# A change to a kernel

A Trainium2 kernel in Tile. Each change is traced through the code before it is run; then its result is given, and at the end why.

## The inputs

From the reference program:

~~~python
kernel_name = 'mk_adaln_ffn_d2_seqx_r8_230b3b'
~~~

The reference program's inputs, by name, type and shape:

~~~text
x: float32 [8, 256, 128]
itok_B_0_2: int32 [8]
itok_B_0_8: int32 [8]
L0_cond_W1: float32 [128, 32]
L0_cond_b1: float32 [32]
L0_cond_v: float32 [32]
L0_ffn_gate_weight: float32 [8, 128]
L0_ffn_w1: float32 [8, 512, 128]
L0_ffn_b1: float32 [8, 512]
L0_ffn_w2: float32 [8, 128, 512]
L0_ffn_b2: float32 [8, 128]
L1_cond_W1: float32 [10, 128, 32]
L1_cond_b1: float32 [10, 32]
L1_cond_W2: float32 [10, 32, 128]
L1_cond_b2: float32 [10, 128]
L1_cond_gamma: float32 [10, 128]
L1_cond_beta: float32 [10, 128]
L1_ffn_gate_w: float32 [128, 8]
L1_ffn_w1: float32 [8, 128, 512]
L1_ffn_b1: float32 [8, 512]
L1_ffn_w2: float32 [8, 512, 128]
L1_ffn_b2: float32 [8, 128]
L1_ffn_gamma: float32 [128]
L1_ffn_beta: float32 [128]
~~~

## The kernel

This version passes the check below. Parts that the changes do not touch are left out, as marked.

~~~python
import itertools
from collections import deque
from contextlib import ExitStack
import concourse.bass as bass
import concourse.tile as tile
from concourse import mybir
from concourse.masks import make_identity
from concourse._compat import with_exitstack
F32 = mybir.dt.float32
I32 = mybir.dt.int32
BF16 = mybir.dt.bfloat16
AF = mybir.ActivationFunctionType
ALU = mybir.AluOpType
AX = mybir.AxisListType
SYNC = mybir.DependencyInfo(mybir.DependencyClass.Sync, mybir.DependencyReason.DATA)
SP, PE, DVE = mybir.EngineType.SP, mybir.EngineType.PE, mybir.EngineType.DVE
ACT, POOL = mybir.EngineType.Activation, mybir.EngineType.Pool
PSUM = bass.MemoryType.PSUM
DRAM = bass.MemoryType.DRAM
B, S, D = 8, 256, 128
P = 128
NT = B * S // P
NG = 4
GT = NT // NG
GN = GT * P
UNITS = [(0, 0, 4), (1, 0, 4), (2, 0, 4), (3, 0, 2), (3, 2, 2)]
NU = len(UNITS)
SLOTS = {2: 17, 3: 21, 4: 39}
E, HC = 8, 4
A = 32
LANE = 64
NL = 10
KTH = 4 * 128 * 6 - 1
NEG = -1.0e30
LN_EPS = 1.0e-5
NSCR = 15
RCAP = NT * P
ROWS = E * RCAP
ROW_BITS = 15
RW = D + 2
NSLOT = SLOTS[NU - 1]
SURE = 36
EARLY = 6
SETTLED = max(SLOTS[NU - 2] + E, 4 * EARLY + E - 1)
NOWHERE = 1 << 20
SEARCH = 16
SEARCH_GAP = 3
CHAIN_GAP = 5
GATES_GAP = 16
DRAIN = 4
LEAD = 5
PRIMED = 3
AHEAD = 2
# ... lines 54 to 60 left out
C_LG = C_B21 + E
C_LB = C_LG + 1
NCOL = C_LB + 1
XW = D + E + 1
def halves(u):
    g, o, nt = UNITS[u]
    b = (g * GT + o) // 2
    return (b, b + 1) if nt == GT else (b, b)
@with_exitstack
def tile_adaln_ffn_d2(ctx: ExitStack, tc: tile.TileContext, x, ptype, lang, cols, b1v,
# ... lines 71 to 73 left out
    const = ctx.enter_context(tc.tile_pool(name="const", bufs=1))
    first = ctx.enter_context(tc.tile_pool(name="first", bufs=E))
    keep = ctx.enter_context(tc.tile_pool(name="keep", bufs=NG))
    work = ctx.enter_context(tc.tile_pool(name="work", bufs=2))
    small = ctx.enter_context(tc.tile_pool(name="small", bufs=4))
    dram = ctx.enter_context(tc.tile_pool(name="dram", bufs=1, space=DRAM))
    psb = ctx.enter_context(tc.tile_pool(name="psb", bufs=4, space=PSUM))
    psy = ctx.enter_context(tc.tile_pool(name="psy", bufs=2, space=PSUM))
    pss = ctx.enter_context(tc.tile_pool(name="pss", bufs=2, space=PSUM))
    xg, xp = [], []
    for g in range(NG):
        xg.append(keep.tile([P, GT, XW], F32, tag="xg", name=f"xg{g}"))
        xp.append(work.tile([P, 2, S], F32, tag="scr", name=f"xp{g}", bufs=NSCR))
    ptb = const.tile([P, B], I32, name="ptb")
    lgi = const.tile([P, B], I32, name="lgi")
    col = const.tile([P, NCOL], F32, name="col")
    bva = const.tile([A, 2], F32, name="bva")
    ident = const.tile([P, P], F32, name="ident")
    beginning = ExitStack()
    beginning.enter_context(tc.manual_schedule(engines={PE, DVE, ACT, POOL}))
    ones = const.tile([P, P], F32, name="ones")
    nc.vector.memset(ones, 1.0)
    make_identity(nc, ident)
    used = const.tile([P, E], F32, name="used")
    nc.vector.memset(used, 0.0)
    nc.gpsimd.dma_start(out=bva, in_=b1v)
    nc.gpsimd.dma_start(out=col, in_=cols)
    nc.gpsimd.dma_start(out=ptb, in_=ptype.partition_broadcast(P))
    for g in range(NG):
        for i, queue in enumerate((nc.sync, nc.scalar)):
            queue.dma_start(out=xp[g][:, i, :], in_=xv[g, i].rearrange("p u d -> p (u d)"))
    nc.sync.dma_start(out=lgi, in_=lang.partition_broadcast(P))
    for g in range(NG):
        for i in range(2):
            nc.sync.dma_start(out=xg[g][:, 2 * i:2 * i + 2, :D], in_=xv[g, i])
    w10s, w20s = [], []
    for e in range(E):
        t = first.tile([P, HC * P], F32, tag="w1", name=f"w10_{e}")
        nc.sync.dma_start(out=t, in_=w10[e])
        w10s.append(t)
        t = first.tile([P, HC, D], F32, tag="w2", name=f"w20_{e}")
        nc.sync.dma_start(out=t, in_=w20[e])
        w20s.append(t)
    for g in range(NG):
        nc.gpsimd.memset(xg[g][:, :, XW - 1:], 1.0)
    of_tile = const.tile([P, 2, 2], F32, name="of_tile")
# ... lines 120 to 123 left out
    hide = work.tile([P, HC, GN], F32, tag="hT", name="hide")[:, :3, :]
    nc.vector.memset(hide, 0.0)
    for i, (sign, keeps) in enumerate(((-1, ALU.is_ge), (1, ALU.is_ge), (1, ALU.not_equal))):
        nc.gpsimd.affine_select(out=hide[:, i, :], in_=hide[:, i, :],
                                pattern=[[sign, 2], [-sign, 2], [-2 * sign, P]], compare_op=keeps, fill=NEG,
                                base=0, channel_multiplier=2 * sign)
    at_home = const.tile([P, B], F32, name="at_home")
    nc.gpsimd.memset(at_home, NEG)
    nc.gpsimd.affine_select(out=at_home, in_=at_home, pattern=[[-A, NG], [-1, 2]], compare_op=ALU.is_equal, fill=0.0,
                            base=0, channel_multiplier=1)
    jrow = const.tile([P, 2], F32, name="jrow")
    nc.gpsimd.iota(jrow, pattern=[[1, 2]], base=0, channel_multiplier=2,
                   allow_small_or_imprecise_dtypes=True)
    ptf = const.tile([P, B], F32, name="ptf")
    nc.gpsimd.tensor_copy(ptf, ptb)
    e0 = const.tile([P, B], F32, name="e0")
    nc.gpsimd.tensor_scalar(e0, ptf, 0.0, None, ALU.is_equal)
    e1 = const.tile([P, B], F32, name="e1")
    nc.gpsimd.tensor_scalar(e1, ptf, 1.0, None, ALU.is_equal)
    kind = const.tile([P, B], I32, name="kind")
    nc.gpsimd.tensor_scalar(ptf, e0, -2.0, 2.0, ALU.mult, ALU.add)
    nc.gpsimd.tensor_tensor(ptf, ptf, e1, ALU.subtract)
    nc.gpsimd.tensor_copy(kind, ptf)
    lws, las, lgs = [], [], []
    langs = [nc.values_load(lgi[0:1, b:b + 1], engines=(SP,), min_val=0, max_val=NL - 1,
                            skip_runtime_bounds_check_because="a language's number") for b in range(B)]
    for u, (g, o, nt) in enumerate(UNITS):
        la = const.tile([LANE + A + 1, D + 1], F32, name=f"lw2_{u}")
        las.append(la)
        for i, b in enumerate(halves(u)):
            if nt == GT or not i:
                t = const.tile([P, A], F32, name=f"lw1_{b}")
                nc.sync.dma_start(out=t, in_=lw1[bass.ds(langs[b] * P, P), :])
                lws.append(t)
            nc.sync.dma_start(out=la[i * LANE:i * LANE + A + 1, :], in_=lw2[bass.ds(langs[b] * (A + 1), A + 1), :])
            if nt == GT or not i:
                t = const.tile([P, 2 * D], F32, name=f"lgb_{b}")
                nc.sync.dma_start(out=t, in_=lgb[bass.ds(langs[b], 1), :].rearrange("o w -> (o w)").partition_broadcast(P))
                lgs.append(t)
    logit = const.tile([P, E, NT], F32, name="logit")
    xT, poolT, resid, gd0 = {}, {}, {}, {}
    done = set()
    def scratch(name):
        return work.tile([P, 2, S], F32, tag="scr", name=name, bufs=NSCR)
    front = work.tile([P, HC, GN], F32, tag="hT", name="front").rearrange("p c n -> p (c n)")
    fwd, bwd, top = (front[:, GN + i * S:GN + (i + 1) * S] for i in range(3))
    nc.gpsimd.memset(fwd[:, 0:1], NEG)
    nc.gpsimd.memset(bwd[:, S - 1:], NEG)
    idle = pss.tile([P, GN], F32, tag="sm", name="idle")
    def pass_time(n, weights, rhs):
        for _ in range(n):
            nc.tensor.matmul(idle[:, :rhs.shape[1]], lhsT=weights, rhs=rhs, start=True, stop=True)
    pass_time(7, ones, ones)
    vw = small.tile([P, 2, A], F32, tag="sl", name="vw", bufs=1)
    nc.vector.memset(vw, 0.0)
    bv = const.tile([P, 2], F32, name="bv")
    def turned_tokens(g):
        tp = psb.tile([P, GT, P], F32, tag="big", name=f"xTp{g}")
        for t in range(GT):
            nc.tensor.transpose(tp[:, t, :], xp[g][:, t // 2, t % 2 * P:(t % 2 + 1) * P], ident)
        xT[g] = keep.tile([P, GN], F32, tag="xT", name=f"xT{g}")
        nc.scalar.copy(xT[g], tp.rearrange("p t d -> p (t d)"))
    units, inner, gps = {}, {}, {}
    def products(g):
        units[g] = psb.tile([P, P], F32, tag="big", name=f"units{g}")
        for t in range(GT):
            nc.tensor.matmul(units[g][t * A:(t + 1) * A, :], lhsT=col[:, C_W1:C_W1 + A],
                             rhs=xT[g][:, t * P:(t + 1) * P], start=True, stop=True)
    def bent(g):
        inner[g] = const.tile([P, P], F32, name=f"inner{g}")
        nc.scalar.activation(inner[g], units[g], AF.Tanh, bias=bv[:, 0:1])
    def gate_logits(g, some=range(GT)):
        if g not in gps:
            space = (psb, "big") if g < 2 else (psy, "y")
            gps[g] = space[0].tile([P, GT, P], F32, tag=space[1], name=f"g0p{g}")
        for t in some:
            nc.tensor.matmul(gps[g][:, t, :], lhsT=xT[g][:, t * P:(t + 1) * P], rhs=col[:, :P], start=True, stop=True)
        if GT - 1 in some and g < 2:
            taken(g)
    def taken(g):
        nc.scalar.copy(xg[g][:, :, D:D + E], gps[g][:, :, C_G0:C_G0 + E])
    sp = pss.tile([P, S], F32, tag="sm", name="scp")
    def scores(groups):
        for u in range(2):
            for g in groups:
                nc.tensor.matmul(sp[g * A:(g + 1) * A, :].rearrange("b (p u) -> b p u", u=2)[:, :, u],
                                 lhsT=vw[:, u, :], rhs=inner[g], start=True, stop=True)
    turned_tokens(0)
    pass_time(1, ones, ones)
    turned_tokens(1)
    bvp = psy.tile([P, 2], F32, tag="y", name="bvp")
    for t in range(GT):
        nc.tensor.matmul(bvp[t * A:(t + 1) * A, :], lhsT=ident[:A, :A], rhs=bva, start=True, stop=True)
    nc.vector.tensor_copy(bv, bvp)
    nc.vector.tensor_scalar(vw[:, :, :2], of_tile, bv[:, 1:2], None, ALU.mult)
    products(0)
    bent(0)
    turned_tokens(2)
    products(1)
    bent(1)
    turned_tokens(3)
    products(2)
    bent(2)
    gate_logits(0, range(2))
    scores(range(2))
    products(3)
    bent(3)
    gate_logits(0, range(2, GT))
    out8 = const.tile([P, 3], F32, name="out8")
    for i, flag in enumerate((e0, e1)):
        own = small.tile([P, B], F32, tag="own", name=f"own{i}", bufs=2)
        nc.vector.tensor_tensor(own, flag, at_home, ALU.mult)
        nc.vector.tensor_reduce(out8[:, i:i + 1], own, AX.X, ALU.add)
    nc.vector.tensor_tensor(out8[:, 2:3], out8[:, 0:1], out8[:, 1:2], ALU.add)
    apart = nc.vector.tensor_scalar(out8[:, 2:3], out8[:, 2:3], -1.0, NEG, ALU.mult, ALU.add)
    cnt = const.tile([P, 2, B], F32, name="cnt")
    for jt in range(2):
        c1 = small.tile([P, 2], F32, tag="c1", name=f"c1_{jt}")
        nc.vector.tensor_scalar(c1[:, 0:1], jrow[:, jt:jt + 1], float(2 - S), None, ALU.add)
        nc.vector.tensor_scalar(c1[:, 1:2], jrow[:, jt:jt + 1], -1.0, 1.0, ALU.mult, ALU.add)
        nc.vector.tensor_scalar(cnt[:, jt, :], e0, c1[:, 0:1], float(S - 1), ALU.mult, ALU.add)
        nc.vector.scalar_tensor_tensor(cnt[:, jt, :], e1, c1[:, 1:2], cnt[:, jt, :], ALU.mult, ALU.add)
    scores(range(2, NG))
    slp = psy.tile([P, NG, 2, 2], F32, tag="y", name="slp")
    for g in range(NG):
        nc.tensor.matmul(slp[:, g], lhsT=inner[g], rhs=vw[:, :, :2],
                         start=True, stop=True)
    sl = const.tile([P, NG, 2, 2], F32, name="sl")
    nc.scalar.copy(sl, slp)
    gate_logits(1)
    pass_time(2, ident, xT[0][:, :S])
    nc.vector.tensor_tensor_scan(fwd[:, 1:], sp[:, :S - 1], out8[:, 1:2].to_broadcast([P, S - 1]), NEG,
                                 ALU.max, ALU.add)
    nc.vector.tensor_tensor_scan(bwd[:, S - 2::-1], sp[:, :0:-1], out8[:, 0:1].to_broadcast([P, S - 1]), NEG,
                                 ALU.max, ALU.add)
    nc.vector.scalar_tensor_tensor(fwd, sp, out8[:, 2:3], fwd, ALU.add, ALU.max)
    nc.vector.tensor_tensor(top.rearrange("b (u p) -> b p u", u=2), fwd.rearrange("b (p u) -> b p u", u=2),
                            bwd.rearrange("b (p u) -> b p u", u=2), ALU.max)
    tops = [psb.tile([P, 2, S], F32, tag="big", name=f"top{g}") for g in range(NG)]
    for i in range(2):
        for g in range(NG):
            quadrant = slice(g * A, (g + 1) * A)
            nc.tensor.matmul(tops[g][:, i, :], lhsT=ident[quadrant, g * A + i:g * A + i + 1].to_broadcast([A, P]),
                             rhs=top[quadrant, :], start=True, stop=True)
    for g in range(2, NG):
        gate_logits(g)
    masks = {}
    def probs(b):
        g, i = b // 2, b % 2
        m = scratch(f"probs{b}")
        table = nc.values_load(kind[0:1, b:b + 1], engines=(DVE,), min_val=0, max_val=2,
                               skip_runtime_bounds_check_because="2 - 2 e0 - e1, of flags")
        nc.vector.tensor_tensor(m, hide[:, bass.ds(table, 1), :].rearrange("p k (t j) -> p (k t) j", t=2),
                                tops[g][:, i, :].unsqueeze(1).to_broadcast([P, 2, S]), ALU.subtract)
        for lt in range(2):
            nc.scalar.activation(m[:, lt, :], m[:, lt, :], AF.Exp, bias=sl[:, g, lt, i:i + 1])
        masks[b] = m
    pooled = {}
    def pool(b, space):
        m, g, i = masks[b], b // 2, b % 2
        pp = space[0].tile([P, 2, XW], F32, tag=space[1], name=f"poolp{b}")
        for jt in range(2):
            for lt in range(2):
                nc.tensor.matmul(pp[:, jt, :], lhsT=m[:, lt, jt * P:(jt + 1) * P], rhs=xg[g][:, 2 * i + lt, :],
                                 start=(lt == 0), stop=(lt == 1))
        pooled[b] = pp
    def scaled(b):
        pp = pooled[b]
        rs = small.tile([P, 2], F32, tag="rs", name=f"rs{b}")
        nc.vector.tensor_tensor(rs, pp[:, :, XW - 1], cnt[:, :, b], ALU.mult)
        nc.vector.reciprocal(rs, rs)
        pooled[b] = scratch(f"pooled{b}")[:, :, :D]
        nc.vector.tensor_tensor(pooled[b], pp[:, :, :D], rs.unsqueeze(2).to_broadcast([P, 2, D]), ALU.mult)
        nc.vector.tensor_tensor(logit.rearrange("p e t -> p t e")[:, 2 * b:2 * b + 2, :], pp[:, :, D:D + E],
                                rs.unsqueeze(2).to_broadcast([P, 2, E]), ALU.mult)
    def turned(g, space):
        tp = space[0].tile([P, GT, P], F32, tag=space[1], name=f"poolTp{g}")
        for t in range(GT):
            nc.tensor.transpose(tp[:, t, :], pooled[2 * g + t // 2][:, t % 2, :], ident)
        poolT[g] = keep.tile([P, GN], F32, tag="poolT", name=f"poolT{g}")
        nc.vector.tensor_copy(poolT[g], tp.rearrange("p t d -> p (t d)"))
        done.add(("pool", g))
    for b in range(B):
        probs(b)
        if b < 2:
            taken(b + 2)
    BIG, Y, SM = (psb, "big"), (psy, "y"), (pss, "sm")
    pool(0, SM)
    pool(1, SM)
    pool(2, Y)
# ... lines 314 to 322 left out
    def poolings():
        pool(7, SM)
        for b in (2, 3, 7):
            scaled(b)
        yield
        yield
        for g in range(1, NG):
            turned(g, SM)
            yield
            yield
    nhalf = const.tile([P, GT], F32, name="nhalf")
    begin = nc.gpsimd.memset(nhalf, -0.5)
    tc.add_manual_dep(begin.ins, apart.ins.name, SYNC, reason="leaves the vector engine its port until then")
    rank = const.tile([P, E], F32, name="rank")
    nc.gpsimd.iota(rank, pattern=[[-1, E]], base=E, channel_multiplier=0,
                   allow_small_or_imprecise_dtypes=True)
    tri = const.tile([P, P], BF16, name="tri")
    nc.gpsimd.memset(tri, 1.0)
    nc.gpsimd.affine_select(out=tri, in_=tri, pattern=[[1, P]], compare_op=ALU.is_gt, fill=0.0,
                            base=0, channel_multiplier=-1)
    one16 = const.tile([P, P], BF16, name="one16")
    nc.gpsimd.memset(one16, 1.0)
    eoff = const.tile([P, E], F32, name="eoff")
    nc.gpsimd.iota(eoff, pattern=[[RCAP, E]], base=0, channel_multiplier=0,
                   allow_small_or_imprecise_dtypes=True)
    dest = const.tile([P, 2, NT], I32, name="dest")
    nc.gpsimd.iota(dest.rearrange("p s (n t) -> p s n t", t=2), pattern=[[1, 2], [4 * P, B], [2, 2]], base=0,
                   channel_multiplier=4)
    full = const.tile([P, NT], F32, name="full")
    nc.gpsimd.iota(full, pattern=[[P, NT]], base=P, channel_multiplier=0,
                   allow_small_or_imprecise_dtypes=True)
    begun = const.tile([P, NT], F32, name="begun")
    nc.gpsimd.iota(begun, pattern=[[P, NT]], base=1, channel_multiplier=0,
                   allow_small_or_imprecise_dtypes=True)
    upto = const.tile([P, E, E], F32, name="upto")
    nc.gpsimd.memset(upto, 1.0)
    nc.gpsimd.affine_select(out=upto, in_=upto, pattern=[[1, E], [-1, E]], compare_op=ALU.is_ge, fill=0.0,
                            base=0, channel_multiplier=0)
    kth = const.tile([P, NSLOT], F32, name="kth")
    nc.gpsimd.iota(kth, pattern=[[1, NSLOT]], base=0, channel_multiplier=0,
                   allow_small_or_imprecise_dtypes=True)
    empty = work.tile([P, GT, RW], F32, tag="zr", name="empty", bufs=4)
    nc.gpsimd.memset(empty, 0.0)
    steps = const.tile([P, SEARCH + 1, 3], I32, name="steps")
    nc.gpsimd.memset(steps, 0)
    half = SEARCH - 2
    nc.gpsimd.tensor_copy(steps[:, half + 1, :], kth[:, 1:4])
    nc.gpsimd.tensor_scalar(steps[:, half, :], kth[:, 1:4], 2.0, None, ALU.mult)
    known = 1
    while known < half + 1:
        n = min(known, half + 1 - known)
        nc.gpsimd.tensor_scalar(steps[:, half + 1 - known - n:half + 1 - known, :], steps[:, half + 1 - n:half + 1, :],
                                float(4 ** known), None, ALU.mult)
        known += n
    nowhere = const.tile([P, GT], F32, name="nowhere")
    nc.gpsimd.memset(nowhere, float(NOWHERE))
    has = [const.tile([LANE + A + 1, S], F32, name=f"ha{i}") for i in range(2)]
    for ha in has:
# ... lines 381 to 383 left out
    b2p = pss.tile([E, P], F32, tag="sm", name="b2p")
    nc.tensor.transpose(b2p, col[:, C_B21:C_B21 + E], ident)
    b2r = const.tile([E, P], F32, name="b2r")
    nc.vector.tensor_copy(b2r, b2p)
    def rows_to_dram(src, n, name):
        tp = pss.tile([P, P], F32, tag="sm", name=f"gTp_{name}")
        nc.tensor.transpose(tp[:n, :], src, ident)
        ts = work.tile([P, P], F32, tag="gT", name=f"gT_{name}")
        nc.vector.tensor_copy(ts[:n, :], tp[:n, :])
        d = dram.tile([n, P], F32, name=f"gd_{name}")
        nc.gpsimd.dma_start(out=d, in_=ts[:n, :])
        return d
    def threshold():
        lflat = logit.rearrange("p e t -> p (e t)")
        def below(values, name):
            n = values.shape[1]
            c = small.tile([P, 3], BF16, tag="kc", name=f"kc_{name}")
            for i in range(n):
                flags = small.tile([P, P], BF16, tag="flags", name=f"fl_{name}_{i}", bufs=2)
                with nc.allow_low_precision("counts up to 128, which bf16 holds exactly"):
                    nc.vector.tensor_scalar(flags, lflat, values[:, i:i + 1], None, ALU.is_lt, ALU.add,
                                            accum_out=c[:, i:i + 1])
            tot = pss.tile([P, 3], F32, tag="sm", name=f"kt_{name}")
            nc.tensor.matmul(tot[:, :n], lhsT=one16, rhs=c[:, :n], start=True, stop=True)
            return tot[:, :n]
        tot = below(steps.bitcast(F32)[:, SEARCH, 0:1], "s")
        found = small.tile([P, 1], I32, tag="found", name="found_s")
        nc.vector.tensor_scalar(found, tot, float(KTH), -1.0, ALU.is_gt, ALU.mult)
        for k, low in enumerate((*range(29, 0, -2), 0)):
            n = 3 if low else 1
            trial = small.tile([P, 3], I32, tag="tr", name=f"tr_{low}")[:, :n]
            nc.vector.tensor_scalar(trial, steps[:, k, :n], found, None, ALU.bitwise_xor)
            for _ in range(SEARCH_GAP if k else 0):
                yield
            tot = below(trial.bitcast(F32), str(low))
            ok = small.tile([P, 3], F32, tag="ok", name=f"ok_{low}")[:, :n]
            up = small.tile([P, 1], F32, tag="up", name=f"up_{low}")
            nc.vector.tensor_scalar(ok, tot, float(KTH), None, ALU.is_le, ALU.add, accum_out=up)
            bits = small.tile([P, 1], I32, tag="bits", name=f"bits_{low}")
            nc.vector.tensor_scalar(bits, up, float(1 << low), None, ALU.mult)
            after = small.tile([P, 1], I32, tag="found", name=f"found_{low}")
            nc.vector.tensor_tensor(after, found, bits, ALU.bitwise_xor)
            found = after
        gate = const.tile([P, P], F32, name="gate")
# ... lines 428 to 431 left out
    def tokens_first(src, nt, name):
        tp = pss.tile([P, GT, P], F32, tag="sm", name=name)
        for t in range(nt):
            nc.tensor.transpose(tp[:, t, :], src[:, t * P:(t + 1) * P], ident)
        return tp[:, :nt, :]
    def normed(src, dst, name):
        nt = src.shape[1]
        mv = small.tile([P, GT, 2], F32, tag="mv", name=f"mv_{name}")
        for t in range(nt):
            st = small.tile([P, 6], F32, tag="st", name=f"st_{name}_{t}")
# ... lines 442 to 445 left out
        ve = small.tile([P, GT], F32, tag="ve", name=f"ve_{name}")[:, :nt]
        nc.vector.tensor_scalar(ve, mv[:, :nt, 1], LN_EPS, None, ALU.add)
        rstd = small.tile([P, GT], F32, tag="rstd", name=f"rstd_{name}")[:, :nt]
        nc.gpsimd.tensor_tensor(rstd, ve, nhalf[:, :nt], ALU.pow)
        yield
        for t in range(nt):
            nc.vector.tensor_scalar(dst[:, t, :], src[:, t, :], mv[:, t, 0:1], rstd[:, t:t + 1],
                                    ALU.subtract, ALU.mult)
            if t == 1:
                yield
    def over_experts(v):
        return v.unsqueeze(2).to_broadcast([P, v.shape[1], E])
    def top_one(v, name):
        nt = v.shape[1]
        mx = small.tile([P, GT], F32, tag="mx", name=f"mx_{name}")[:, :nt]
        nc.vector.tensor_reduce(mx, v, AX.X, ALU.max)
        s = small.tile([P, GT, E], F32, tag="s", name=f"s_{name}")[:, :nt, :]
        nc.vector.tensor_tensor(s, v, over_experts(mx), ALU.is_equal)
        nc.vector.tensor_tensor(s, s, rank.unsqueeze(1).to_broadcast([P, nt, E]), ALU.mult)
        ms = small.tile([P, GT], F32, tag="ms", name=f"ms_{name}")[:, :nt]
        nc.vector.tensor_reduce(ms, s, AX.X, ALU.max)
        oh = small.tile([P, GT, E], F32, tag="oh", name=f"oh_{name}")[:, :nt, :]
        nc.vector.tensor_tensor(oh, s, over_experts(ms), ALU.is_equal)
        return oh, mx
    xs = dram.tile([ROWS + GT * P, RW], F32, name="xs")
    ys = dram.tile([2 * NT * P, D], F32, name="ys")
    last, lists, scatters, tiles = [None], {}, [], []
    holding = const.tile([P, E], F32, name="holding")
    b2d = dram.tile([E, P], F32, name="b2d")
    b2all = const.tile([P, E, D], F32, name="b2all")
    w21 = const.tile([P, E, HC * D], F32, name="w21")
    nc.gpsimd.tensor_copy(empty.bitcast(I32)[:, :, D], nowhere)
    nc.sync.dma_start(out=b2d, in_=b2r)
    for e in range(E):
        nc.sync.dma_start(out=w21[:, e, :], in_=w21d[e].rearrange("p c d -> p (c d)"))
    nc.sync.dma_start(out=b2all.rearrange("p e d -> p (e d)"),
                      in_=b2d.rearrange("e d -> (e d)").partition_broadcast(P))
    rows = xs.rearrange("(p m t) c -> p m (t c)", p=P, t=GT)
    nc.sync.dma_start(out=rows, in_=empty.rearrange("p t c -> p (t c)").unsqueeze(1).to_broadcast(list(rows.shape)))
    def cumulated(f, name):
        shape = [P, 2, E, E]
        c3 = small.tile(shape, F32, tag="c3", name=f"c3_{name}", bufs=1)
        nc.vector.tensor_tensor(c3, upto.unsqueeze(1).to_broadcast(shape), f.unsqueeze(2).to_broadcast(shape), ALU.mult)
        cf = small.tile([P, 2, E], F32, tag="cf", name=f"cf_{name}", bufs=2)
        nc.vector.tensor_reduce(cf, c3, AX.X, ALU.add)
        nc.vector.tensor_scalar(cf[:, 1, :], cf[:, 1, :], cf[:, 0, E - 1:], None, ALU.add)
        return cf
    def tiles_of(counts, edges, name, f=None):
        c2 = small.tile([P, E, NT], F32, tag="c2", name=f"c2_{name}", bufs=1)
        nc.vector.tensor_tensor(c2, counts.unsqueeze(2).to_broadcast([P, E, NT]),
                                edges.unsqueeze(1).to_broadcast([P, E, NT]), ALU.is_ge)
        if f is None:
            f = small.tile([P, E], F32, tag="f", name=f"nf_{name}", bufs=2)
        nc.vector.tensor_reduce(f, c2, AX.X, ALU.add)
        return f
    def listed(f, cf, first, k0, k1, name):
        n = k1 - k0
        shape = [P, n, 2 * E]
        past = small.tile(shape, F32, tag="past", name=f"past_{name}", bufs=1)
        nc.vector.tensor_tensor(past, kth[:, :n].unsqueeze(2).to_broadcast(shape),
                                cf.rearrange("p i e -> p (i e)").unsqueeze(1).to_broadcast(shape), ALU.is_ge)
        ek = small.tile([P, n], F32, tag="ek", name=f"ek_{name}", bufs=1)
        nc.vector.tensor_reduce(ek, past, AX.X, ALU.add)
        nc.vector.scalar_tensor_tensor(ek, past[:, :, E - 1], -float(E), ek, ALU.mult, ALU.add)
        step = small.tile([P, 2 * E], F32, tag="step", name=f"step_{name}", bufs=1)
        fl = first.rearrange("p i e -> p (i e)")
        nc.vector.tensor_tensor(step[:, :2 * E - 1], fl[:, :2 * E - 1], fl[:, 1:], ALU.subtract)
        nc.vector.tensor_copy(step[:, 2 * E - 1:], fl[:, 2 * E - 1:])
        nc.vector.tensor_tensor(step, step, f.rearrange("p i e -> p (i e)"), ALU.add)
        nc.vector.tensor_tensor(past, past, step.unsqueeze(1).to_broadcast(shape), ALU.mult)
        row = small.tile([P, n], F32, tag="row", name=f"row_{name}", bufs=1)
        nc.vector.tensor_reduce(row, past, AX.X, ALU.add)
        nc.vector.tensor_tensor(row, kth[:, :n], row, ALU.subtract)
        nc.vector.tensor_scalar(row, row, fl[:, 0:1], None, ALU.add)
        nc.vector.tensor_scalar(row, row, float(P), None, ALU.mult)
        nc.vector.scalar_tensor_tensor(row, ek, float(RCAP), row, ALU.mult, ALU.add)
        nc.vector.tensor_scalar(row, row, float(ROWS), None, ALU.min)
        nc.vector.tensor_scalar(ek, ek, float(E - 1), None, ALU.min)
        rows = const.tile([P, 2, n], I32, name=f"rows_{name}")
        nc.vector.scalar_tensor_tensor(rows[:, 0, :], ek, float(1 << ROW_BITS), row, ALU.mult, ALU.add)
        nc.vector.tensor_copy(rows[:, 1, :], ek)
        return rows
    def adapt(u, acc):
        g, o, nt = UNITS[u]
        n, t0 = nt * P, g * GT + o
        batches = range(t0 // 2, (t0 + nt) // 2)
        x2T = work.tile([P, GN], F32, tag="x2T", name=f"x2T{u}")[:, :n]
        nc.vector.tensor_tensor(x2T, acc, xT[g][:, o * P:o * P + n], ALU.add)
        yield
        fp = tokens_first(acc, nt, f"fp{u}")
        x2 = work.tile([P, GT, D], F32, tag="x2", name=f"x2_{u}")[:, :nt, :]
# ... lines 537 to 539 left out
        hp = psb.tile([LANE + A, S], F32, tag="big", name=f"adp{u}")[:, :m]
        ha = has[u % 2][:, :m]
        for i, b in enumerate(halves(u)):
            nc.tensor.matmul(hp[lanes[i], :], lhsT=lws[b], rhs=x2T[:, i * m:(i + 1) * m], start=True, stop=True)
        for lane in lanes:
            nc.vector.tensor_scalar(ha[lane, :], hp[lane, :], las[u][lane, D:D + 1], 0.0, ALU.add, ALU.max)
        yield
        yield
        dps = [psb.tile([P, 2, D], F32, tag="big", name=f"dp{u}_{i}") for i in range(2)]
        for t in range(nt // 2):
            for i, lane in enumerate(lanes):
                rows = slice(lane.start, lane.stop + 1)
                nc.tensor.matmul(dps[i][:, t, :], lhsT=ha[rows, t * P:(t + 1) * P], rhs=las[u][rows, :D],
                                 start=True, stop=True)
        z = work.tile([P, GT, D], F32, tag="xr", name=f"xr{u}")[:, :nt, :]
        for i in range(2):
# ... lines 556 to 560 left out
        for i, b in enumerate(batches):
            zb = z[:, 2 * i:2 * i + 2, :]
            nc.vector.tensor_tensor(zb, zb, lgs[b][:, :D].unsqueeze(1).to_broadcast([P, 2, D]), ALU.mult)
            nc.vector.tensor_tensor(zb, zb, lgs[b][:, D:].unsqueeze(1).to_broadcast([P, 2, D]), ALU.add)
            yield
        zr = [work.tile([P, GT, RW], F32, tag="zr", name=f"zr{u}_{s}", bufs=4)[:, :nt, :] for s in range(2)]
        zn = zr[0][:, :, :D]
        yield from normed(z, zn, f"f{u}")
        if nt == GT:
            resid[g] = keep.tile([P, GT, D], F32, tag="xT", name=f"resid{g}")
        elif not o:
            resid[g] = const.tile([P, GT, D], F32, name=f"resid{g}")
# ... lines 573 to 579 left out
        zp = psb.tile([P, GT, P], F32, tag="big", name=f"znp{u}")[:, :nt, :]
        for t in range(nt):
            nc.tensor.transpose(zp[:, t, :], zn[:, t, :], ident)
        if nt == GT:
            zt = keep.tile([P, GN], F32, tag="poolT", name=f"znT{u}")
        else:
            zt = work.tile([P, n], F32, tag="znT", name=f"znT{u}", bufs=1)
        nc.vector.tensor_scalar(zt, zp.rearrange("p t d -> p (t d)"), col[:, C_LG:C_LG + 1],
                                col[:, C_LB:C_LB + 1], ALU.mult, ALU.add)
        yield
        yield
        if nt == GT:
            lq = pss.tile([P, P], F32, tag="sm", name=f"l1q{u}")
            for t in range(nt):
                nc.tensor.matmul(lq[t * A:(t + 1) * A, :], lhsT=col[:, C_G1:C_G1 + A], rhs=zt[:, t * P:(t + 1) * P],
                                 start=True, stop=True)
            ls = work.tile([P, P], F32, tag="gT", name=f"l1s{u}")
            nc.vector.tensor_copy(ls, lq)
            yield
            yield
            lp = pss.tile([P, GT, A], F32, tag="sm", name=f"l1p{u}")
            nc.tensor.transpose(lp.rearrange("p t c -> p (t c)"), ls, ident)
            lp = lp[:, :, :E]
        else:
            lp = pss.tile([P, GT, E], F32, tag="sm", name=f"l1p{u}")[:, :nt, :]
            for t in range(nt):
                nc.tensor.matmul(lp[:, t, :], lhsT=zt[:, t * P:(t + 1) * P], rhs=col[:, C_G1:C_G1 + E],
                                 start=True, stop=True)
        lg = small.tile([P, GT, E], F32, tag="ex", name=f"lg{u}")[:, :nt, :]
        nc.vector.tensor_copy(lg, lp)
        oh1, l1 = top_one(lg, f"p{u}")
        yield
        rest = small.tile([P, GT, E], F32, tag="ex2", name=f"rest{u}")[:, :nt, :]
# ... lines 613 to 615 left out
        th = small.tile([P, GT], F32, tag="den", name=f"th{u}")[:, :nt]
        nc.vector.tensor_tensor(th, l1, l2, ALU.subtract)
        nc.scalar.activation(th, th, AF.Tanh, scale=0.5)
        sel = small.tile([P, GT, E], BF16, tag="sel", name=f"sel{u}")[:, :nt, :]
        nc.vector.tensor_tensor(sel, oh1, oh2, ALU.add)
        sofar = small.tile([P, GT + 1, E], BF16, tag="sofar", name=f"sofar{u}", bufs=2)[:, :nt + 1, :]
# ... lines 622 to 630 left out
        kp = pss.tile([P, GT + 1, E], F32, tag="sm", name=f"kp{u}")[:, :nt + 1, :]
        flat = kp.rearrange("p t e -> p (t e)")
        nc.tensor.matmul(flat, lhsT=one16, rhs=sofar.rearrange("p t e -> p (t e)"), start=True, stop=False)
        nc.tensor.matmul(flat[:, :nt * E], lhsT=tri, rhs=sel.rearrange("p t e -> p (t e)"), start=False, stop=True)
        for s in range(2):
            nc.vector.tensor_scalar(zr[s][:, :, D + 1], th, 0.5 - s, 0.5, ALU.mult, ALU.add)
        yield
        at = small.tile([P, GT, E], F32, tag="at", name=f"at_{u}")[:, :nt, :]
        nc.vector.tensor_tensor(at, kp[:, :nt, :], eoff.unsqueeze(1).to_broadcast([P, nt, E]), ALU.add)
        if u in SLOTS:
            counts = small.tile([P, E], F32, tag="counts", name=f"counts{u}", bufs=2)
            nc.vector.tensor_copy(counts, kp[:, nt, :])
        if t0 < 2 * EARLY <= t0 + nt:
            some = small.tile([P, E], F32, tag="some", name="some", bufs=1)
            nc.vector.tensor_copy(some, kp[:, 2 * EARLY - t0, :])
            tiles_of(some, begun, "some", holding)
        for s, oh in enumerate((oh1, oh2)):
            wh = small.tile([P, GT, E], F32, tag="s", name=f"wh{u}_{s}")[:, :nt, :]
            nc.vector.tensor_tensor(wh, oh, at, ALU.mult)
            pos = small.tile([P, GT], I32, tag="pos", name=f"pos{u}_{s}")[:, :nt]
            with nc.allow_low_precision("whole numbers below 2 ** 24"):
                nc.vector.tensor_reduce(pos, wh, AX.X, ALU.add)
            for t in range(nt):
                move = nc.gpsimd.indirect_dma_start(
                    out=xs, out_offset=bass.IndirectOffsetOnAxis(ap=pos[:, t:t + 1], axis=0),
                    in_=zr[s][:, t, :], in_offset=None)
                tc.declare_no_dep(move.ins, group="scattered", reason="no two tokens share a row")
                tc.add_to_no_dep_group("scattered", move.ins)
                scatters.append((u, move.ins.name))
                tc.add_to_no_dep_group(f"scattered {u}", move.ins)
                for v in range(u):
                    if v in SLOTS:
                        tc.declare_no_dep(move.ins, group=f"loads {v}", reason="full tiles get no more rows")
            yield
        if u in SLOTS:
            k0, k1 = SLOTS.get(u - 1, 0), SLOTS[u]
            f = tiles_of(counts, begun if u == NU - 1 else full, str(u))
            at2, f2, new = (small.tile([P, 2, E], F32, tag=t, name=f"{t}{u}", bufs=1) for t in ("at2", "f2", "new"))
            nc.vector.tensor_copy(at2[:, 0, :], used)
            nc.vector.tensor_tensor(at2[:, 1, :], f, holding, ALU.min)
            nc.vector.tensor_tensor(at2[:, 1, :], at2[:, 1, :], used, ALU.max)
            nc.vector.tensor_tensor(f2[:, 0, :], at2[:, 1, :], used, ALU.subtract)
            nc.vector.tensor_tensor(f2[:, 1, :], f, at2[:, 1, :], ALU.subtract)
            cf = cumulated(f2, str(u))
            lists[u] = listed(f2, cf, at2, k0, k1, str(u))
            if u == NU - 1:
                total = const.tile([P, 1], I32, name="total")
                nc.vector.tensor_copy(total, cf[:, 1, E - 1:])
                tiles.append(total)
            if u < NU - 1:
                nc.vector.tensor_tensor(new, cf, f2, ALU.subtract)
                nc.vector.tensor_scalar(new, new, -1.0, float(k1 - k0), ALU.mult, ALU.add)
                nc.vector.tensor_scalar(new, new, 0.0, None, ALU.max)
                nc.vector.tensor_tensor(new, new, f2, ALU.min)
                for i in range(2):
# ... lines 686 to 688 left out
    def run(key, steps):
        yield from steps
        done.add(key)
    ready = itertools.count(-GATES_GAP)
    gates0 = []
    def pump():
        if gd0:
            n = next(ready)
            if not n:
                gates0.append(gd0[0])
            if waiting and n >= 0 and n % DRAIN == 0:
                waiting.popleft()()
        if behind:
            if next(behind[0], done) is done:
                behind.popleft()
    def finished(key):
        while key not in done:
            pump()
    def layer(name, act, sources, w1s, w2s, cb1, cb2, gates, before, then, early):
        accs, missing = {}, [E] * NU
        def accumulate(u, e, y, bias):
            g, o, nt = UNITS[u]
            n, t0 = nt * P, e * NT + g * GT + o
            gbc = work.tile([P, GN], F32, tag="gbc", name=f"gbc_{name}{u}_{e}", bufs=4)[:, :n]
            nc.sync.dma_start(out=gbc, in_=gates[0][t0:t0 + nt, :].rearrange("t p -> (t p)").partition_broadcast(P))
            begun = u in accs
            if not begun:
                accs[u] = work.tile([P, GN], F32, tag="acc", name=f"acc_{name}{u}", bufs=3)[:, :n]
            part = work.tile([P, GN], F32, tag="part", name=f"part_{name}{u}_{e}")[:, :n] if begun else accs[u]
# ... lines 718 to 726 left out
        def second(u, e, hT):
            nt = UNITS[u][2]
            n = nt * P
            yp = psy.tile([P, GN], F32, tag="y", name=f"yp_{name}{u}_{e}")[:, :n]
# ... lines 731 to 737 left out
            else:
                y = scratch(f"y_{name}{u}_{e}").rearrange("p a b -> p (a b)")[:, :n]
                nc.scalar.activation(y, yp, AF.Identity, bias=b2)
                waiting.append(lambda u=u, e=e, y=y: accumulate(u, e, y, None))
        due = deque()
        for u, (g, o, nt) in enumerate(UNITS):
            n = nt * P
            finished((before, g))
            for e in range(E):
                hT = work.tile([P, HC, GN], F32, tag="hT", name=f"hT_{name}{u}_{e}")[:, :, :n]
                for c in range(HC):
                    hp = psb.tile([P, GN], F32, tag="big", name=f"hp_{name}{u}_{e}_{c}")[:, :n]
# ... lines 750 to 760 left out
    def listing(k):
        return min(u for u in SLOTS if k < SLOTS[u])
    def expert(k, *engines):
        rows, i = lists[listing(k)], k - SLOTS.get(listing(k) - 1, 0)
        return nc.values_load(rows[0:1, 1, i:i + 1], engines=engines, min_val=0, max_val=E - 1,
                              skip_runtime_bounds_check_because="at most E - 1, a sum of flags")
    def fetch(k):
        u = listing(k)
        rows, i = lists[u], k - SLOTS.get(u - 1, 0)
        both = nc.values_load(rows[0:1, 0, i:i + 1], engines=(SP,), min_val=0, max_val=((E - 1) << ROW_BITS) + ROWS,
                              skip_runtime_bounds_check_because="at most E - 1, and at most ROWS")
        at = (both & ((1 << ROW_BITS) - 1)).with_bounds(min_val=0, max_val=ROWS)
        ek = (both >> ROW_BITS).with_bounds(min_val=0, max_val=E - 1)
        xt = work.tile([P, RW], F32, tag="xt", name=f"xt{k}", bufs=LEAD + 2 * AHEAD + 2)
        move = nc.sync.dma_start(out=xt, in_=xs[bass.ds(at, P), :])
        for v, name in scatters if k in (0, *SLOTS.values()) else ():
            if v <= u:
                tc.add_manual_dep(move.ins, name, SYNC, reason="rows of full tiles")
# ... lines 779 to 781 left out
        wt = first.tile([P, HC * P], F32, tag="w1", name=f"wt{k}")
# ... lines 783 to 785 left out
    def turn(k, xt, wt):
        tp = pss.tile([P, P], F32, tag="sm", name=f"xtp{k}")
        nc.tensor.transpose(tp, xt[:, :D], ident)
        xc = work.tile([P, P], F32, tag="xc", name=f"xc{k}", bufs=AHEAD + 3)
        nc.vector.tensor_scalar(xc, tp, col[:, C_LG:C_LG + 1], col[:, C_LB:C_LB + 1], ALU.mult, ALU.add)
        b1 = small.tile([P, HC], F32, tag="b1", name=f"b1_{k}", bufs=AHEAD + 3)
        nc.vector.tensor_copy(b1, b1all[:, bass.ds(expert(k, DVE), 1), :].rearrange("p o c -> p (o c)"))
        return k, xt, wt, xc, b1
    def hidden(k, xt, wt, xc, b1):
        hp = psb.tile([P, HC, P], F32, tag="big", name=f"hps{k}")
        hT = work.tile([P, HC, P], F32, tag="scr", name=f"hs{k}", bufs=NSCR)
        b2 = work.tile([P, GN], F32, tag="gbc", name=f"b2_{k}", bufs=4)[:, :D]
        nc.vector.tensor_tensor(b2, b2all[:, bass.ds(expert(k, DVE), 1), :].rearrange("p o d -> p (o d)"),
                                xt[:, D + 1:D + 2].to_broadcast([P, D]), ALU.mult)
        for c in range(HC):
            nc.tensor.matmul(hp[:, c, :], lhsT=wt[:, c * P:(c + 1) * P], rhs=xc, start=True, stop=True)
        for c in range(HC):
            nc.scalar.activation(hT[:, c, :], hp[:, c, :], AF.Gelu, bias=b1[:, c:c + 1])
        return k, xt, hT, b2
    def output(k, xt, hT, b2):
        ek = expert(k, PE)
        yp = psy.tile([P, D], F32, tag="y", name=f"yps{k}")
# ... lines 808 to 810 left out
        yt = first.tile([P, HC, D], F32, tag="w2", name=f"yt{k}")[:, 0, :]
# ... lines 812 to 815 left out
        tc.declare_no_dep(move.ins, group="outputs", reason="no two outputs share a row")
# ... lines 817 to 825 left out
    def load(n, part, queue, group=None):
        y = work.tile([P, 2, 2 * D], F32, tag="scr", name=f"yg{n}_{part.start}", bufs=NSCR)[:, part, :]
        move = queue.dma_start(out=y, in_=yv[n, :, part, :])
        if group:
            tc.add_to_no_dep_group(group, move.ins)
        loaded.append((n, part, y))
    def add():
        n, part, y = loaded.popleft()
        o = resid[n // 2][:, n % 2 * 2 + part.start:n % 2 * 2 + part.stop, :]
        tc.keep_in_program_order(nc.vector.tensor_tensor(o, y[:, :, :D], o, ALU.add))
        tc.keep_in_program_order(nc.vector.tensor_tensor(o, o, y[:, :, D:], ALU.add))
        return n, part, o
    def store(queue, n, part, o):
        tc.keep_in_program_order(queue.dma_start(out=of[n][:, part, :], in_=o))
    fetched, flipped, hid = deque(), deque(), deque()
    def proceed(ahead, between=lambda: None):
        if len(flipped) > ahead:
            hid.append(hidden(*flipped.popleft()))
        between()
        if len(hid) > ahead:
            output(*hid.popleft())
    def ahead(k):
        if k < SURE:
            finished(("first", listing(k)))
            fetched.append(fetch(k))
    def early():
        for k in range(LEAD + PRIMED):
            ahead(k)
        for _ in range(PRIMED):
            flipped.append(turn(*fetched.popleft()))
# ... lines 856 to 898 left out
def kernel(**inputs):
# ... lines 900 to 904 left out
    i = {k: _np.asarray(v) for k, v in inputs.items()}
    def rows(a):
        return a.reshape(E, HC, P).transpose(2, 0, 1).reshape(P, E * HC)
    cols = _np.concatenate([
# ... lines 909 to 930 left out
    ins, args = {}, []
    for name, a in arrays.items():
        a = _np.ascontiguousarray(a)
        ins[f"in_{name}_dram"] = a
        args.append(nc.dram_tensor(f"in_{name}_dram", a.shape, _mybir.dt.from_np(a.dtype), kind="ExternalInput").ap())
    args.append(nc.dram_tensor("out_0_dram", (B, S, D), F32, kind="ExternalOutput").ap())
# ... lines 937 to 941 left out
~~~

## The check

Each version is built for the chip and then run in the instruction-level simulator with its race detector on. The run must end, and the outputs must be finite and agree with the reference within bounds. A version can fail by a data race, a semaphore race, a deadlock, NaN or inf, wrong values, a read of memory that it has not written, or a refusal by the build. The simulator fills memory that was never written with NaN and refuses most reads of bytes that still belong to an earlier tile. Tile gives a tile its slot at its first write; tiles of one tag take their slots in the order in which the code first writes them, while other ready work may be reordered; a deadlock over slots is found when the kernel is built.

## Change 1, to the kernel above

~~~diff
--- before.py
+++ after.py
@@ -97,11 +97,11 @@
     used = const.tile([P, E], F32, name="used")
     nc.vector.memset(used, 0.0)
     nc.gpsimd.dma_start(out=bva, in_=b1v)
-    nc.gpsimd.dma_start(out=col, in_=cols)
     nc.gpsimd.dma_start(out=ptb, in_=ptype.partition_broadcast(P))
     for g in range(NG):
         for i, queue in enumerate((nc.sync, nc.scalar)):
             queue.dma_start(out=xp[g][:, i, :], in_=xv[g, i].rearrange("p u d -> p (u d)"))
+    nc.sync.dma_start(out=col, in_=cols)
     nc.sync.dma_start(out=lgi, in_=lang.partition_broadcast(P))
     for g in range(NG):
         for i in range(2):
@@ -173,7 +173,7 @@
     def pass_time(n, weights, rhs):
         for _ in range(n):
             nc.tensor.matmul(idle[:, :rhs.shape[1]], lhsT=weights, rhs=rhs, start=True, stop=True)
-    pass_time(7, ones, ones)
+    pass_time(5, ones, ones)
     vw = small.tile([P, 2, A], F32, tag="sl", name="vw", bufs=1)
     nc.vector.memset(vw, 0.0)
     bv = const.tile([P, 2], F32, name="bv")
@@ -209,26 +209,21 @@
                 nc.tensor.matmul(sp[g * A:(g + 1) * A, :].rearrange("b (p u) -> b p u", u=2)[:, :, u],
                                  lhsT=vw[:, u, :], rhs=inner[g], start=True, stop=True)
     turned_tokens(0)
-    pass_time(1, ones, ones)
     turned_tokens(1)
     bvp = psy.tile([P, 2], F32, tag="y", name="bvp")
     for t in range(GT):
         nc.tensor.matmul(bvp[t * A:(t + 1) * A, :], lhsT=ident[:A, :A], rhs=bva, start=True, stop=True)
     nc.vector.tensor_copy(bv, bvp)
     nc.vector.tensor_scalar(vw[:, :, :2], of_tile, bv[:, 1:2], None, ALU.mult)
+    turned_tokens(2)
     products(0)
     bent(0)
-    turned_tokens(2)
-    products(1)
-    bent(1)
     turned_tokens(3)
-    products(2)
-    bent(2)
-    gate_logits(0, range(2))
+    for g in range(1, NG):
+        products(g)
+        bent(g)
     scores(range(2))
-    products(3)
-    bent(3)
-    gate_logits(0, range(2, GT))
+    scores(range(2, NG))
     out8 = const.tile([P, 3], F32, name="out8")
     for i, flag in enumerate((e0, e1)):
         own = small.tile([P, B], F32, tag="own", name=f"own{i}", bufs=2)
@@ -236,22 +231,14 @@
         nc.vector.tensor_reduce(out8[:, i:i + 1], own, AX.X, ALU.add)
     nc.vector.tensor_tensor(out8[:, 2:3], out8[:, 0:1], out8[:, 1:2], ALU.add)
     apart = nc.vector.tensor_scalar(out8[:, 2:3], out8[:, 2:3], -1.0, NEG, ALU.mult, ALU.add)
-    cnt = const.tile([P, 2, B], F32, name="cnt")
-    for jt in range(2):
-        c1 = small.tile([P, 2], F32, tag="c1", name=f"c1_{jt}")
-        nc.vector.tensor_scalar(c1[:, 0:1], jrow[:, jt:jt + 1], float(2 - S), None, ALU.add)
-        nc.vector.tensor_scalar(c1[:, 1:2], jrow[:, jt:jt + 1], -1.0, 1.0, ALU.mult, ALU.add)
-        nc.vector.tensor_scalar(cnt[:, jt, :], e0, c1[:, 0:1], float(S - 1), ALU.mult, ALU.add)
-        nc.vector.scalar_tensor_tensor(cnt[:, jt, :], e1, c1[:, 1:2], cnt[:, jt, :], ALU.mult, ALU.add)
-    scores(range(2, NG))
     slp = psy.tile([P, NG, 2, 2], F32, tag="y", name="slp")
     for g in range(NG):
         nc.tensor.matmul(slp[:, g], lhsT=inner[g], rhs=vw[:, :, :2],
                          start=True, stop=True)
     sl = const.tile([P, NG, 2, 2], F32, name="sl")
     nc.scalar.copy(sl, slp)
+    gate_logits(0)
     gate_logits(1)
-    pass_time(2, ident, xT[0][:, :S])
     nc.vector.tensor_tensor_scan(fwd[:, 1:], sp[:, :S - 1], out8[:, 1:2].to_broadcast([P, S - 1]), NEG,
                                  ALU.max, ALU.add)
     nc.vector.tensor_tensor_scan(bwd[:, S - 2::-1], sp[:, :0:-1], out8[:, 0:1].to_broadcast([P, S - 1]), NEG,
@@ -263,8 +250,10 @@
     for i in range(2):
         for g in range(NG):
             quadrant = slice(g * A, (g + 1) * A)
-            nc.tensor.matmul(tops[g][:, i, :], lhsT=ident[quadrant, g * A + i:g * A + i + 1].to_broadcast([A, P]),
-                             rhs=top[quadrant, :], start=True, stop=True)
+            row = nc.tensor.matmul(tops[g][:, i, :], lhsT=ident[quadrant, g * A + i:g * A + i + 1].to_broadcast([A, P]),
+                                   rhs=top[quadrant, :], start=True, stop=True)
+            if i:
+                tc.add_to_no_dep_group("second rows", row.ins)
     for g in range(2, NG):
         gate_logits(g)
     masks = {}
@@ -273,8 +262,10 @@
         m = scratch(f"probs{b}")
         table = nc.values_load(kind[0:1, b:b + 1], engines=(DVE,), min_val=0, max_val=2,
                                skip_runtime_bounds_check_because="2 - 2 e0 - e1, of flags")
-        nc.vector.tensor_tensor(m, hide[:, bass.ds(table, 1), :].rearrange("p k (t j) -> p (k t) j", t=2),
-                                tops[g][:, i, :].unsqueeze(1).to_broadcast([P, 2, S]), ALU.subtract)
+        less = nc.vector.tensor_tensor(m, hide[:, bass.ds(table, 1), :].rearrange("p k (t j) -> p (k t) j", t=2),
+                                       tops[g][:, i, :].unsqueeze(1).to_broadcast([P, 2, S]), ALU.subtract)
+        if not i:
+            tc.declare_no_dep(less.ins, group="second rows", reason="reads its group's first row")
         for lt in range(2):
             nc.scalar.activation(m[:, lt, :], m[:, lt, :], AF.Exp, bias=sl[:, g, lt, i:i + 1])
         masks[b] = m
@@ -303,10 +294,17 @@
         poolT[g] = keep.tile([P, GN], F32, tag="poolT", name=f"poolT{g}")
         nc.vector.tensor_copy(poolT[g], tp.rearrange("p t d -> p (t d)"))
         done.add(("pool", g))
+    cnt = const.tile([P, 2, B], F32, name="cnt")
     for b in range(B):
         probs(b)
         if b < 2:
             taken(b + 2)
+    for jt in range(2):
+        c1 = small.tile([P, 2], F32, tag="c1", name=f"c1_{jt}")
+        nc.vector.tensor_scalar(c1[:, 0:1], jrow[:, jt:jt + 1], float(2 - S), None, ALU.add)
+        nc.vector.tensor_scalar(c1[:, 1:2], jrow[:, jt:jt + 1], -1.0, 1.0, ALU.mult, ALU.add)
+        nc.vector.tensor_scalar(cnt[:, jt, :], e0, c1[:, 0:1], float(S - 1), ALU.mult, ALU.add)
+        nc.vector.scalar_tensor_tensor(cnt[:, jt, :], e1, c1[:, 1:2], cnt[:, jt, :], ALU.mult, ALU.add)
     BIG, Y, SM = (psb, "big"), (psy, "y"), (pss, "sm")
     pool(0, SM)
     pool(1, SM)
~~~

### Trace

1. Hunks in order.
- H1: the `col` load moves from the gpsimd queue to `nc.sync`, after the `xp` loads.
- H2: `pass_time(7)` becomes `pass_time(5)`, writing `idle` (pss "sm").
- H3: one `pass_time` goes. `turned_tokens`, `products`, `bent` and `scores` are reordered, and `gate_logits(0, ...)` is removed here. This touches the psb "big" allocation order, `sp` and `inner`.
- H4: the `cnt` block and `scores(range(2, NG))` leave this place. `gate_logits(0)` is added before `gate_logits(1)`, and `pass_time(2, ident, ...)` goes.
- H5: the `tops[g][:, 1, :]` matmuls join the group "second rows".
- H6: for even b, the DVE subtract in `probs` is declared independent of "second rows".
- H7: `cnt` is declared before the probs loop and filled after it (small "c1").

2. H1. Is the new queue legal, and is the read ordered? `col` is F32. A plain copy with no cast suits the sync queue. The dtype of `cols` is set in the partly omitted `kernel` and is not guessed; the printed lines show no cast. Every reader comes after `nc.sync.dma_start(out=col, in_=cols)` in program order, so Tile draws a read-after-write wait on that DMA's completion. The move opens no gap.

3. H2 and the removed `pass_time` calls. `idle` is only written, never read. The five remaining matmuls still give it a slot. The removed `pass_time(2, ident, xT[0][:, :S])` carried a wait on `xT[0]`, which `products(0)` has by its own read. `idle` is now released earlier, which only frees a pss slot sooner.

4. H3, psb "big" with 4 slots. New first-write order: xTp0, xTp1, xTp2, units0, xTp3, units1, units2, units3, g0p0, g0p1, top0..top3.
- xTp3 is the fifth tile and needs a release. xTp0 is freed by `nc.scalar.copy(xT[0], ...)`, which is earlier on ACT and depends only on PE work already issued.
- units1 and units2 find xTp1 and xTp2 freed by their copies.
- units3 needs units0 (freed by `bent(0)`) or xTp3 (freed by its copy). `bent(0)` needs `bv`, written by `nc.vector.tensor_copy(bv, bvp)` earlier.
- g0p0 and g0p1 need `bent(1)` and `bent(2)`, which come earlier in program order.
- The four tops need all four slots. These wait on `bent(3)`, `taken(0)` and `taken(1)`. `gate_logits(0)` now runs with `some=range(GT)`, so `GT - 1 in some and g < 2` holds and `taken(0)` is issued before the tops.
Every release depends only on earlier instructions, so no cycle forms under the manual schedule.

5. H3, `scores`. `scores(range(2))` reads `inner[0]` and `inner[1]`; `scores(range(2, NG))` reads `inner[2]` and `inner[3]`. All four `bent(g)` calls now precede both. `vw` is written by the memset and by `tensor_scalar(vw[:, :, :2], of_tile, bv[:, 1:2], ...)` before them. `sp` partitions 0..127 are fully written, u = 0 and 1, before the scans read `sp[:, :S - 1]`. All matmuls use `start=True, stop=True`, so cleared written-bits do not matter.

6. psy "y" with 2 slots: bvp, slp, g0p2, g0p3. This order is unchanged. g0p2 needs bvp freed by the `bv` copy, and g0p3 needs slp freed by `nc.scalar.copy(sl, slp)`. Both come earlier.

7. H7. `cnt` is read in `scaled` as `cnt[:, :, b]`, and `scaled` is called only after `pool(0, SM)`. The fill loop for jt = 0, 1 writes `cnt[:, jt, :]` in full just before `pool(0, SM)`. Its inputs `jrow`, `e0` and `e1` come from earlier gpsimd instructions. The c1 tag needs 2 of 4 slots. `cnt` is written before it is read.

8. H5, layout of `tops[g]`. The shape is `[P, 2, S]` F32, so 2 × 256 × 4 = 2048 bytes per partition, which is exactly one PSUM bank. Row 0 is bytes 0..1023 and row 1 is bytes 1024..2047 of the same bank. Each matmul has `lhsT` of shape `[A, P]`, so its output covers all 128 partitions, which is all four quadrants. PE issue order: (i0,g0), (i0,g1), (i0,g2), (i0,g3), then (i1,g0) .. (i1,g3), then `gate_logits(2)` and `gate_logits(3)`. The last four tops matmuls form "second rows".

9. H6, trips.
- b = 0: g = 0, i = 0. DVE reads `tops[0][:, 0, :]`. The read-after-write edge to matmul (i0,g0) stays. The edge to (i1,g0), which Tile's same-bank tracking drew before, is removed by `tc.declare_no_dep(less.ins, group="second rows", ...)`.
- b = 1: i = 1, no declaration, so it waits on (i1,g0).
- b = 2: it reads the tops[1] bank. DVE's queue is FIFO and b = 1 has seen PE up to (i1,g0), the fifth matmul. The writer (i1,g1) is the sixth and is not covered.
- b = 4 and b = 6 are alike: (i1,g2) is one past what b = 3 saw, and (i1,g3) is one past what b = 5 saw.
- b = 7 waits properly.

10. Does another edge order `less` for b = 0 after (i1,g0)? Its other operands are as follows.
- `hide` is written by a DVE memset and gpsimd `affine_select`.
- `table` is loaded from `kind`, a gpsimd product.
- `m` is a "scr" tile. With NSCR = 15 and only xp0..xp3 allocated before it, its slot is fresh and carries no release wait.
- The previous DVE compute instruction is the `tensor_tensor` writing `top`, which precedes all tops matmuls.
The Trainium skill, "TensorE: Matmul & The Clock Gate", states that matmuls start and finish in program order. That lets a later matmul's completion cover an earlier one, but not the reverse. Waiting on the first matmul says nothing of the fifth. No line closes the suspicion.

11. Is an unordered pair on disjoint bytes harmful? The stated reason, "reads its group's first row", is true by address. The Trainium skill, "PSUM — Partial Sum Buffer", states that two engines on one bank and quadrant collide even on disjoint columns, that the reader mostly gets wrong data, and that guards must go by bank, not by address. Here PE writes bytes 1024..2047 of tops[0]'s bank on all quadrants while DVE reads bytes 0..1023 on all quadrants. DVE's read of 512 broadcast elements per partition can start once the first matmul completes, and the fifth matmul follows three matmuls later, so real overlap is plausible too. This is a PSUM bank conflict with nothing ordering the two accesses.

12. Remaining places. `taken(2)` and `taken(3)` in the probs loop read g0p2 and g0p3 in psy, with their edges untouched. SBUF allocations are the same tiles, so space is unchanged. No new operand breaks an engine rule: `less` still has one PSUM input. The declarations name existing instructions, and the group is filled before it is used.

13. Weighing. Slots, initialisation and values hold (steps 2 to 7 and 12). The one fault is the unordered pair of the PE write `tops[0][:, 1, :]` and the DVE read `tops[0][:, 0, :]` in one bank. The missing edge is absent on every schedule, it is first met at b = 0, and it recurs at b = 2, 4 and 6. The build should succeed, and the race detector is expected to report the bank conflict before any output is compared.

Verdict before the run: it fails with a data race (chance of passing: 14 in 100).

### Result

The version failed with a data race.

~~~text
PsumBankConflict: PSUM bank conflict (core 0): DVE READ(top0_378) and the earlier PE WRITE(top0_378) both use PSUM bank 2, partitions 0-31, and nothing orders them: the earlier instruction is PE instruction #66 and engine DVE is only synchronized with PE instructions through #62.
Prior Instruction I-386 :  PE Matmult out=[dt.float32@top0_378_set+256:[[512, 128], [1, 256]]] in=[dt.float32@front_262_set+1024:[[2048, 32], [1, 256]], dt.float32@ident_93_set+1:[[128, 32], [0, 128]]] start_tensor_calc=True stop_tensor_calc=True tile_size=(32, 128) tile_position=(0, 0)  update:S[PE_49]+=4
Current Instruction I-405 : DVE TensorTensor wait:S[PE_49]>=62 out=[dt.float32@probs0_401_set:[[512, 128], [1, 512]]] in=[dt.float32@hide_164_set:R[DVE_tmp_6054][[2048, 128], [1, 512]], dt.float32@top0_378_set:[[512, 128], [0, 2], [1, 256]]] op=AluOpType.subtract  update:S[DVE_49]++1
~~~

## Trying a fix

Steps 8 to 11 found it: `probs0_401` reads `top0_378` after S[PE_49]>=62, the first row's matmul; PE instruction #66, at offset +256, is the second row's. Dropping the exemption restores all four edges; looping by group keeps the early start.

~~~diff
--- before.py
+++ after.py
@@ -248,11 +248,9 @@
                             bwd.rearrange("b (p u) -> b p u", u=2), ALU.max)
     tops = [psb.tile([P, 2, S], F32, tag="big", name=f"top{g}") for g in range(NG)]
-    for i in range(2):
-        for g in range(NG):
+    for g in range(NG):
+        for i in range(2):
             quadrant = slice(g * A, (g + 1) * A)
-            row = nc.tensor.matmul(tops[g][:, i, :], lhsT=ident[quadrant, g * A + i:g * A + i + 1].to_broadcast([A, P]),
-                                   rhs=top[quadrant, :], start=True, stop=True)
-            if i:
-                tc.add_to_no_dep_group("second rows", row.ins)
+            nc.tensor.matmul(tops[g][:, i, :], lhsT=ident[quadrant, g * A + i:g * A + i + 1].to_broadcast([A, P]),
+                             rhs=top[quadrant, :], start=True, stop=True)
     for g in range(2, NG):
         gate_logits(g)
@@ -263,8 +261,6 @@
         table = nc.values_load(kind[0:1, b:b + 1], engines=(DVE,), min_val=0, max_val=2,
                                skip_runtime_bounds_check_because="2 - 2 e0 - e1, of flags")
-        less = nc.vector.tensor_tensor(m, hide[:, bass.ds(table, 1), :].rearrange("p k (t j) -> p (k t) j", t=2),
-                                       tops[g][:, i, :].unsqueeze(1).to_broadcast([P, 2, S]), ALU.subtract)
-        if not i:
-            tc.declare_no_dep(less.ins, group="second rows", reason="reads its group's first row")
+        nc.vector.tensor_tensor(m, hide[:, bass.ds(table, 1), :].rearrange("p k (t j) -> p (k t) j", t=2),
+                                tops[g][:, i, :].unsqueeze(1).to_broadcast([P, 2, S]), ALU.subtract)
         for lt in range(2):
             nc.scalar.activation(m[:, lt, :], m[:, lt, :], AF.Exp, bias=sl[:, g, lt, i:i + 1])
~~~

Each subtract now waits for both writes to its bank, and for b = 0 that is only the second of the eight matmuls. The tops are still first written in the order top0 to top3, so the slot waits keep their direction. Both rows of a group use one row tile, and each group has its own bank. The remaining risk is a fault in the other reordered lines that the conflict hid. Chance of passing: 88 in 100.

The patched version passed the check.

The run confirms that each subtract is ordered after both writes to its bank, and that the new matmul order builds without a deadlock; the patched version was not run on a chip. This cures the fault. It gives up the overlap in which an even `b` reads its first row before the second is written: b = 0 now waits for the second of the eight matmuls, not the first. The loop swap was not tested apart from the removed declaration.

## Why change 1 failed

The deciding rule comes from the message and from the Trainium skill, "PSUM — Partial Sum Buffer": two engines on one bank and quadrant collide even on disjoint columns. A chip would be exposed to `PSUM_COLLISION` and wrong reads if the two overlap; that was not run. In the original kernel the same read was protected by Tile's same-bank edge, which was left in place.

The trace in hindsight. The forecast before the first run was right, and steps 8 to 11 decided it. Step 4 miscounted the psb releases. `units3` and g0p0 take the two slots freed by `bent(0)` and the copy out of xTp3, so g0p0 does not need `bent(1)`. g0p1 then needs `bent(1)`, and the four tops wait on `bent(2)`, `bent(3)`, `taken(0)` and `taken(1)`, four releases where the step listed three. All of these come earlier in program order, so the step's conclusion stands. Step 2 touched the left-out `kernel` for the dtype of `cols` and said so; the build went through, so the sync-queue load was accepted. The runs also bear out the conclusion of steps 4 and 6: no deadlock was found at build. The recurrences at b = 2, 4 and 6 were not run to a report, since the message names only `probs0`; the patched version restores their edges as well.

To carry over. When a change adds `declare_no_dep` between two engines' accesses to PSUM, compute whether both slices touch one 2 KiB bank in one quadrant. If they do, disjoint columns do not justify dropping the edge; the pair needs some other order between them.
